# A change to a kernel

A Trainium2 kernel in raw Bass. Each change is traced through the code before it is run; then its result is given, and at the end why.

## The inputs

From the reference program:

~~~python
kernel_name = 'mk_adj_resnorm_d4_adj_512_94b99a'
~~~

The reference program's inputs, by name, type and shape:

~~~text
x: float32 [3327, 512]
adj: int32 [3327, 3327]
L0_gnn_W_self: float32 [512, 512]
L0_gnn_b_self: float32 [512]
L0_gnn_W_nb: float32 [512, 512]
L0_gnn_b_nb: float32 [512]
L0_gnn_W_comb: float32 [1024, 512]
L0_gnn_b_comb: float32 [512]
L1_gnn_W1: float32 [512, 512]
L1_gnn_b1: float32 [512]
L1_gnn_a1: float32 [512]
L1_gnn_a2: float32 [512]
L1_gnn_b2: float32 []
L2_gnn_W: float32 [8, 512, 64]
L2_gnn_a1: float32 [8, 64]
L2_gnn_a2: float32 [8, 64]
L3_gnn_W: float32 [8, 512, 64]
L3_gnn_a: float32 [8, 128]
~~~

## The kernel

This version passes the check below. Parts that the changes do not touch are left out, as marked.

~~~python
from contextlib import ExitStack
import concourse.bass as bass
from concourse import mybir
ALU = mybir.AluOpType
ACT = mybir.ActivationFunctionType
AX = mybir.AxisListType.X
F32 = mybir.dt.float32
BF16 = mybir.dt.bfloat16
F32R = mybir.dt.float32r
I32 = mybir.dt.int32
U8 = mybir.dt.uint8
RMAX = bass.bass_isa.ReduceOp.max
P = 128
BANK = 512
N = 3327
T = -(-N // P)
NP = T * P
LAST = N - (T - 1) * P
D = 512
C = D // P
# ... lines 21 to 25 left out
class Chain:
    def __init__(self, eng, sem):
        self.eng, self.sem, self.base, self.n = eng, sem, 0, 0
    def at(self, base):
        self.base, self.n = base, 0
    def link(self, ins):
        ins.then_inc(self.sem, 1)
        self.n += 1
        self.eng.wait_ge(self.sem, self.base + self.n)
def each_tile(eng, step):
    with eng.Fori(0, T // 2 - 1) as pair:
        for p in range(2):
            step(pair * 2 + p, p, 2)
    for p in range(2):
        step(T - 2 + p, p, 1 - p)
def row_tile(dram, t):
    return dram.rearrange("(t p) d -> t p d", p=P)[t]
def gnn_kernel(nc, x, adj, L0_gnn_W_self, L0_gnn_b_self, L0_gnn_W_nb, L0_gnn_b_nb, L0_gnn_W_comb, L0_gnn_b_comb,
               L1_gnn_W1, L1_gnn_b1, L1_gnn_a1, L1_gnn_a2, L1_gnn_b2, L2_gnn_W, L2_gnn_a1, L2_gnn_a2,
               L3_gnn_W, L3_gnn_a, out):
# ... lines 46 to 58 stand in the diff
        head = lambda w: w.rearrange("h d o -> d h o")
        layers = [
            dict(H=1, W=L1_gnn_W1, a1=L1_gnn_a1.rearrange("(h o) -> h o", h=1),
                 a2=L1_gnn_a2.rearrange("(h o) -> h o", h=1), b1=L1_gnn_b1, b2=L1_gnn_b2, elu=True),
            dict(H=8, W=head(L2_gnn_W), a1=L2_gnn_a1, a2=L2_gnn_a2, b1=None, b2=None, elu=True),
            dict(H=8, W=head(L3_gnn_W), a1=L3_gnn_a[:, 0:64], a2=L3_gnn_a[:, 64:128], b1=None, b2=None, elu=False),
        ]
        for n, layer in enumerate(layers, 1):
            with ExitStack() as whole:
                m.attention_state(nc, whole, f"L{n}", layer["H"])
                with ExitStack() as s:
                    project(nc, s, m, f"L{n}", layer)
                m.end_stage()
                with ExitStack() as s:
                    if layer["H"] == 1:
                        attend_one_head(nc, s, m, f"L{n}")
                    else:
                        attend_heads(nc, s, m, f"L{n}", layer["H"])
                m.end_stage()
                if layer["H"] > 1:
                    with ExitStack() as s:
                        finish_heads(nc, s, m, f"L{n}", layer["H"], layer["elu"], out if n == len(layers) else None)
                    m.end_stage()
class Memory:
# ... lines 83 to 89 stand in the diff
        self.stats = sb("stats", [P, T, 6], F32)
        self.y = dram("y_scratch", [NP, D])
        self.x = dram("x_scratch", [NP, D])
        self.self_part = dram("self_scratch", [NP, D])
        self.h = dram("h_scratch", [NP, D])
        self.rows = dram("r_scratch", [8, NP])
        self.num = dram("num_scratch", [T, 8, 64, P])
        self.den = dram("den_scratch", [T, 8, P])
        self.nc, self.stage_sems = nc, []
    def sem(self, name):
        self.stage_sems.append(self.nc.alloc_semaphore(name=name))
        return self.stage_sems[-1]
    def end_stage(self):
        self.nc.clear_and_free_semaphores(self.stage_sems)
        self.stage_sems = []
        self.nc.all_engine_barrier()
    def attention_state(self, nc, ctx, name, H):
        sb = lambda n, s, d: ctx.enter_context(nc.sbuf_tensor(f"{name}_{n}", s, d))
        self.u = sb("u", [P, H, T], F32)
        self.b = sb("b", [P, H, T], F32)
# ... lines 110 to 116 stand in the diff
        ps = lambda n, s: s2.enter_context(nc.psum_tensor(n, s, F32))
        space = m.zs[:].rearrange("p t s d -> p (t s d)").bitcast(F32)
        size = 2 * C * D
        w_in, wT, wc = (space[:, n * size:(n + 1) * size].rearrange("p (w c n) -> p w c n", w=2, c=C) for n in range(3))
        bias_col = sb("bias_col", [P, 2, C])
        bias_wide = sb("bias_wide", [P, 2, C, P])
        bias_comb = sb("bias_comb", [P, D])
        ones = sb("ones_row", [P, P])
# ... lines 125 to 133 stand in the diff
                sp.dma_start(w_in[:, 0], w_self.rearrange("(c p) n -> p c n", p=P)).then_inc(loaded, 16)
                sp.dma_start(w_in[:, 1], w_nb.rearrange("(c p) n -> p c n", p=P)).then_inc(loaded, 16)
                sp.dma_start(wc[:, 0], w_comb[0:D].rearrange("(c p) n -> p c n", p=P)).then_inc(loaded, 16)
                sp.dma_start(wc[:, 1], w_comb[D:2 * D].rearrange("(c p) n -> p c n", p=P)).then_inc(loaded, 16)
                with nc.allow_non_contiguous_dma("two small bias columns"):
                    sp.dma_start(bias_col[:, 0], b_self.rearrange("(c p) -> p c", p=P)).then_inc(loaded, 16)
                    sp.dma_start(bias_col[:, 1], b_nb.rearrange("(c p) -> p c", p=P)).then_inc(loaded, 16)
                sp.dma_start(bias_comb[:], b_comb.partition_broadcast(P)).then_inc(loaded, 16)
                sp.wait_ge(loaded, 7 * 16)
            @block.gpsimd
            def _(pool):
                nc.gpsimd.memset(m.ident[:], 0.0).then_inc(zeroed, 1)
                nc.gpsimd.memset(m.identb[:], 0.0).then_inc(zeroed, 1)
                pool.wait_ge(zeroed, 2)
                for t in (m.ident, m.identb):
                    nc.gpsimd.affine_select(out=t[:], in_=t[:], compare_op=ALU.not_equal, fill=1.0, base=0,
                                            pattern=[[-1, P]], channel_multiplier=1).then_inc(ident_ready, 1)
            @block.vector
            def _(dve):
                nc.vector.memset(ones[:], 1.0).then_inc(wide, 1)
                dve.wait_ge(wide, 1)
                dve.wait_ge(loaded, 7 * 16)
                for w in range(2):
                    for c in range(C):
# ... lines 158 to 165 stand in the diff
            def _(act):
# ... lines 167 to 172 stand in the diff
                pe.wait_ge(loaded, 7 * 16)
                for n in range(2 * C):
                    w, c = n // C, n % C
                    if n >= 2:
                        pe.wait_ge(copied, n - 1)
                    for k in range(C):
                        last = nc.tensor.transpose(pT[:, n % 2, k * P:(k + 1) * P],
                                                   w_in[:, w, k, c * P:(c + 1) * P], m.ident[:])
                    last.then_inc(transposed, 1)
                pe.wait_ge(copied, 2 * C)
                for n in range(2 * C):
                    w, k = n // C, n % C
                    if n >= 2:
                        pe.wait_ge(product_used, n - 1)
                    for c in range(C):
                        last = nc.tensor.matmul(pF[:, n % 2], wT[:, w, c, k * P:(k + 1) * P], wc[:, w, c],
                                                start=c == 0, stop=c == C - 1)
                    last.then_inc(product, 1)
                pe.wait_ge(wide, 2 * C + 1)
                for n in range(2 * C):
# ... lines 193 to 210 stand in the diff
        def _(sp):
            sp.wait_ge(cleared, 1)
            def load(t, p, left):
                sp.wait_ge(transposed, t + 1)
                if not left:
                    sp.dma_start(x_in[0:LAST, p], x[(T - 1) * P:N]).then_inc(x_here[p], 16)
                else:
                    full = x[0:(T - 1) * P].rearrange("(t p) d -> t p d", p=P)
                    sp.dma_start(x_in[:, p], full[t]).then_inc(x_here[p], 16)
            each_tile(sp, load)
        @block.gpsimd
        def _(pool):
            nc.gpsimd.memset(x_in[:], 0.0).then_inc(cleared, 1)
        @block.tensor
        def _(pe):
            def transposes(t, p):
                pe.wait_ge(x_here[p], (t - p) * 8 + 16)
                pe.wait_ge(xT_ready, t + 1)
                for c in range(C):
                    last = nc.tensor.transpose(pT[:, p, c * P:(c + 1) * P], x_in[:, p, c * P:(c + 1) * P], m.ident[:])
                last.then_inc(transposed, 1)
            def products(t, p, left):
                if left:
# ... lines 234 to 257 stand in the diff
                act.wait_ge(z_ready, t + 3)
                nc.scalar.activation(m.zs[:, t, 0], pZ[:, p], ACT.Copy).then_inc(z_top, 1)
                act.wait_ge(self_made, t + 3)
                act.dma_start(row_tile(m.self_part, t), self_out[:, p]).then_inc(stored[p], 16)
            copy_xT(0, 0)
            each_tile(act, step)
            for p in range(2):
                act.wait_ge(stored[p], 16 * (T // 2 + 1))
        @block.vector
        def _(dve):
            dve.sem_inc(self_made, 2)
            dve.sem_inc(pZ_read, 2)
# ... lines 270 to 276 stand in the diff
                nc.vector.tensor_tensor(self_out[:, p], pS[:, p], m.fold_bias[:], ALU.add).then_inc(self_made, 1)
                dve.wait_ge(z_top, t + 1)
                nc.vector.tensor_tensor(rest[:, p], pZ[:, p], m.zs[:, t, 0], ALU.subtract).then_inc(pZ_read, 1)
                dve.wait_ge(pZ_read, t + 3)
                own.link(nc.vector.tensor_copy(m.zs[:, t, 1], rest[:, p]))
                nc.vector.tensor_tensor(m.zs[:, t, 2], rest[:, p], m.zs[:, t, 1], ALU.subtract)
            each_tile(dve, step)
def aggregate(nc, ctx, m, x, adj):
    sb = lambda n, s, d=F32: ctx.enter_context(nc.sbuf_tensor(n, s, d))
    HALF = NP // 2
    GROUP = 8
    GROUPS = -(-T // GROUP)
    adj_in = sb("ag_adj", [P, 2, HALF], I32)
    masked = sb("ag_masked", [P, NP], BF16)
# ... lines 291 to 297 left out
    pT = ctx.enter_context(nc.psum_tensor("ag_pT", [P, GROUPS, GROUP, P], BF16))
    pA = ctx.enter_context(nc.psum_tensor("ag_pA", [P, 2, BANK], F32))
    adj_here = [m.sem(f"ag_adj_here{h}") for h in range(2)]
    cleared, adj_masked, transposed, maskT_ready, stored_mask, aggregated, pA_read, rows_here, rows_used, y_ready, \
        y_stored, chain = (m.sem("ag_" + n) for n in (
            "cleared", "adj_masked", "transposed", "maskT_ready", "stored_mask", "aggregated", "pA_read", "rows_here",
            "rows_used", "y_ready", "y_stored", "chain"))
    with nc.Block() as block:
        @block.sync
        def _(sp):
            sp.wait_ge(cleared, 2)
            def load(t, p, left):
                for h in range(2):
                    cols = HALF if h == 0 else N - HALF
                    sp.wait_ge(adj_masked, t * 2 + h + 1)
                    if not left:
                        sp.dma_start(adj_in[0:LAST, h, 0:cols], adj[(T - 1) * P:N, h * HALF:h * HALF + cols])\
                          .then_inc(adj_here[h], 16)
                    else:
                        full = adj[0:(T - 1) * P].rearrange("(t p) j -> t p j", p=P)
# ... lines 318 to 321 left out
        def _(pool):
            pool.memset(x_in[:], 0.0).then_inc(cleared, 1)
            def step(t, p, left):
                pool.wait_ge(maskT_ready, (t + 2) * GROUPS)
                nc.gpsimd.tensor_copy(m.mask[:, :, bass.ts(t, P)], maskT[:, p]).then_inc(stored_mask, 1)
# ... lines 327 to 329 left out
        def _(act):
            act.wait_ge(cleared, 2)
            def rows(t, left):
                act.wait_ge(rows_used, t + 1)
                if not left:
# ... lines 335 to 339 left out
            def copies(t, p):
                act.wait_ge(aggregated, t + 1)
                act.wait_ge(stored_mask, t + 1)
                for g in range(GROUPS):
                    k = min(GROUP, T - g * GROUP)
                    act.wait_ge(transposed, t * GROUPS + g + 1)
                    nc.scalar.activation(maskT[:, p, g * GROUP:g * GROUP + k], pT[:, g, 0:k],
                                         ACT.Copy).then_inc(maskT_ready, 1)
# ... lines 348 to 358 left out
        def _(pe):
            def transposes(t, p):
                for g in range(GROUPS):
# ... lines 362 to 365 left out
                    for c in range(k):
                        last = nc.tensor.transpose(pT[:, g, c], masked[:, bass.ts(g * GROUP + c, P)], m.identb[:])
                    last.then_inc(transposed, 1)
            def step(t, p, left):
# ... lines 370 to 373 left out
                for j in range(T):
                    for part in range(3):
                        last = nc.tensor.matmul(pA[:, p], maskT[:, p, j], m.zs[:, j, part],
                                                start=j == 0 and part == 0, stop=j == T - 1 and part == 2)
                last.then_inc(aggregated, 1)
# ... lines 379 to 382 left out
        def _(dve):
            own = Chain(dve, chain)
            nc.vector.memset(adj_in[:], 0).then_inc(cleared, 1)
# ... lines 386 to 389 left out
            def mask_rows(t):
                if not isinstance(t, int) or t > 0:
                    dve.wait_ge(transposed, t * GROUPS)
                for h in range(2):
                    dve.wait_ge(adj_here[h], (t + 1) * 16)
                    nc.vector.tensor_scalar(masked[:, h * HALF:(h + 1) * HALF], adj_in[:, h], 0.0, 0.0, ALU.is_gt,
                                            ALU.add, accum_out=degree[:, t, h:h + 1]).then_inc(adj_masked, 1)
            def step(t, p, left):
                if left >= 2:
                    mask_rows(t + 2)
                own.at(t * 5)
                dve.wait_ge(adj_masked, t * 2 + 4)
                own.link(nc.vector.tensor_tensor(small[:, 0:1], degree[:, t, 0:1], degree[:, t, 1:2], ALU.add))
                own.link(nc.vector.tensor_scalar(m.empty[:, bass.ts(t, 1)], small[:, 0:1], 0.0, None, ALU.is_equal))
# ... lines 404 to 407 left out
                nc.vector.scalar_tensor_tensor(out=part[:], in0=pA[:, p], scalar=small[:, 1:2], in1=self_in[:],
                                               op0=ALU.mult, op1=ALU.add).then_inc(pA_read, 1)
# ... lines 410 to 419 left out
def load_moments(nc, dve, own, m, mean, rstd, work, std_ready):
# ... lines 421 to 423 left out
    own.link(v.tensor_tensor(work[:], st[:, :, 1], st[:, :, 4], ALU.subtract))
    own.link(v.tensor_scalar(mean[:], mean[:], 0.5, None, ALU.mult))
    own.link(v.tensor_scalar(work[:], work[:], 0.5, None, ALU.mult))
    own.link(v.tensor_tensor(work[:], work[:], work[:], ALU.mult))
    own.link(v.tensor_tensor(rstd[:], st[:, :, 2], st[:, :, 5], ALU.add))
    own.link(v.tensor_scalar(rstd[:], rstd[:], 1.0 / D, EPS, ALU.mult, ALU.add))
    own.link(v.tensor_tensor(work[:], work[:], rstd[:], ALU.add))
    std_ready(work)
MOMENT_LINKS = 8
def project(nc, ctx, m, name, layer):
    H, b1, b2 = layer["H"], layer["b1"], layer["b2"]
    O = D // H
    PARTS = 2 if H > 1 else 1
    ROWS = H * T // PARTS
    sb = lambda n, s, d=F32: ctx.enter_context(nc.sbuf_tensor(f"{name}p_{n}", s, d))
    ps = lambda n, s: ctx.enter_context(nc.psum_tensor(f"{name}p_{n}", s, F32))
    W = sb("W", [P, C, D])
    a1, a2 = sb("a1", [P, H, O]), sb("a2", [P, H, O])
# ... lines 442 to 448 stand in the diff
    f1, f2, R = sb("f1", [P, H, T]), sb("f2", [P, H, T]), sb("R", [P, H, T])
    f2_top, f2_max = sb("f2_top", [P, H]), sb("f2_max", [P, H])
    mean, rstd, shift, work = (sb(n, [P, T]) for n in ("mean", "rstd", "shift", "work"))
    over_n = sb("over_n", [P, P])
    rT = sb("rT", [P, 2, P])
    pT, pH = ps("pT", [P, 2, BANK]), ps("pH", [P, 2, BANK])
    pR, pM = ps("pR", [P, 2, BANK]), ps("pM", [P, BANK])
# ... lines 456 to 473 stand in the diff
                sp.dma_start(b1_wide[:], b1.partition_broadcast(P)).then_inc(loaded, 16)
                sp.dma_start(b2_wide[:], b2.partition_broadcast(P)).then_inc(loaded, 16)
            def load(t, p, left):
                sp.wait_ge(x_ready, t + 1)
                sp.dma_start(y_in[:, p], row_tile(m.y, t)).then_inc(y_here[p], 16)
            each_tile(sp, load)
            for q in range(PARTS):
                sp.wait_ge(rows_out, q + 1)
                heads = m.rows[q * (H // PARTS):(q + 1) * (H // PARTS)]
                sp.dma_start(heads.rearrange("h (t p) -> (h t) p", p=P), rT[0:ROWS, q]).then_inc(rows_stored, 16)
            sp.wait_ge(rows_stored, 16 * PARTS)
        @block.gpsimd
        def _(pool):
            own = Chain(pool, summed)
            nc.gpsimd.memset(h_sum[:], 0.0).then_inc(sum_start, 1)
            pool.wait_ge(sum_start, 1)
            def step(t, p, left):
                pool.wait_ge(h_ready, t + 3)
                own.at(t + 2)
                rows = P if left else LAST
                own.link(nc.gpsimd.tensor_tensor(h_sum[0:rows], h_sum[0:rows], h_out[0:rows, p], ALU.add))
            each_tile(pool, step)
            pool.wait_ge(tops, 1)
            nc.gpsimd.partition_all_reduce(f2_max[:], f2_top[:], P, RMAX).then_inc(maxed, 1)
        @block.tensor
        def _(pe):
            def transposes(t, p):
                pe.wait_ge(x_ready, t + 3)
                pe.wait_ge(xT_ready, t + 1)
                for c in range(C):
                    last = nc.tensor.transpose(pT[:, p, c * P:(c + 1) * P], x_out[:, p, c * P:(c + 1) * P], m.ident[:])
                last.then_inc(transposed, 1)
# ... lines 506 to 519 stand in the diff
            pe.wait_ge(exps, 3)
            flat = R[:].rearrange("p h t -> p (h t)")
            for q in range(PARTS):
# ... lines 523 to 531 stand in the diff
                act.wait_ge(x_stored[p], (t - p) * 8 + 16)
                nc.scalar.activation(x_out[:, p], y_in[:, p], ACT.Identity, scale=rstd[:, bass.ts(t, 1)],
                                     bias=shift[:, bass.ts(t, 1)]).then_inc(x_ready, 1)
                act.wait_ge(x_ready, t + 3)
                act.dma_start(row_tile(m.x, t), x_out[:, p]).then_inc(x_stored[p], 16)
# ... lines 537 to 543 stand in the diff
                if b1 is None:
                    act.wait_ge(projected, t + 3)
                    act.wait_ge(f_done, t * 2 + 2)
                    act.wait_ge(summed, t + 1)
                    act.wait_ge(h_stored[p], (t - p) * 8 + 16)
                    nc.scalar.activation(h_out[:, p], pH[:, p], ACT.Copy).then_inc(h_ready, 1)
                if left >= 2:
                    copy_xT(t + 2, p)
                act.wait_ge(h_ready, t + 3)
                act.dma_start(row_tile(m.h, t), h_out[:, p]).then_inc(h_stored[p], 16)
            act.wait_ge(moments_ready, 1)
            for t in range(2):
                normalise(t, t)
            for t in range(2):
                copy_xT(t, t)
# ... lines 559 to 562 left out
            for n, t in enumerate((m.b, m.u, R)):
                act.wait_ge(args, n + 1)
                nc.scalar.activation(t[:, 0:H], t[:, 0:H], ACT.Exp).then_inc(exps, 1)
        @block.vector
        def _(dve):
            v = nc.vector
            own = Chain(dve, chain)
            own.link(v.memset(over_n[:], 1.0 / N))
            dve.sem_inc(x_ready, 2)
            dve.sem_inc(projected, 2)
            dve.sem_inc(transposed, 2)
            dve.sem_inc(h_ready, 2)
            dve.sem_inc(f_done, 4)
            dve.sem_inc(summed, 2)
            for p in range(2):
                dve.sem_inc(x_stored[p], 16)
                dve.sem_inc(h_stored[p], 16)
            def std(w):
                dve.sem_inc(var_ready, 1)
            load_moments(nc, dve, own, m, mean, rstd, work, std)
            dve.wait_ge(std_ready, 1)
# ... lines 584 to 608 stand in the diff
            wide = lambda a: a[:].rearrange("p (h o) -> p h o", o=1).broadcast_to([P, H, T])
            own.link(v.tensor_tensor(f2[:], f2[:], wide(f2_max), ALU.subtract))
            v.tensor_scalar(m.b[:, 0:H], f2[:], B_SHIFT, None, ALU.add).then_inc(args, 1)
            v.tensor_scalar(m.u[:, 0:H], f2[:], -(1 - SLOPE), -U_SHIFT, ALU.mult, ALU.add).then_inc(args, 1)
            own.link(v.tensor_tensor(f1[:], f1[:], wide(f2_max), ALU.add))
            if b2 is not None:
                own.link(v.tensor_scalar(f1[:], f1[:], b2_wide[:], None, ALU.add))
            own.link(v.tensor_scalar(f1[:], f1[:], 1 - SLOPE, -U_SHIFT, ALU.mult, ALU.add))
            v.tensor_scalar(R[:], f1[:], R_TOP, None, ALU.min).then_inc(args, 1)
            dve.wait_ge(meaned, 1)
            v.tensor_copy(m.mean_h[:], pM[:])
            for q in range(PARTS):
                dve.wait_ge(rowsT, q + 1)
                v.tensor_copy(rT[0:ROWS, q], pR[0:ROWS, q, 0:P]).then_inc(rows_out, 1)
class Finish:
    def __init__(self, nc, sb, m, name, elu):
# ... lines 625 to 630 left out
        self.x_here = [m.sem(f"{name}_x_here{p}") for p in range(2)]
        self.y_stored = [m.sem(f"{name}_y_stored{p}") for p in range(2)]
        self.shared, self.negated, self.exped, self.y_ready, self.acc_read, self.chain, self.chain2 = (
            m.sem(f"{name}_{n}") for n in ("shared", "negated", "exped", "y_ready", "acc_read", "chain", "chain2"))
    def start(self, dve):
# ... lines 636 to 638 left out
        self.own, self.own2 = Chain(dve, self.chain), Chain(dve, self.chain2)
# ... lines 640 to 655 left out
    def divide(self, dve, t, p, den, pieces):
        v, m, own, share = self.nc.vector, self.m, self.own, self.share[:, p]
        own.at(t * 2)
        heads = den.shape[1]
        own.link(v.tensor_scalar(self.rden[:, 0:heads], den, m.empty[:, bass.ts(t, 1)], None, ALU.add))
        own.link(v.reciprocal(self.rden[:, 0:heads], self.rden[:, 0:heads]))
        if heads == 1:
            for to, num in pieces:
                last = v.tensor_scalar(share[:, to], num, self.rden[:, 0:1], None, ALU.mult)
        else:
            r = self.rden[:, 0:heads].rearrange("p (h o) -> p h o", o=1).broadcast_to([P, heads, D // heads])
            last = v.tensor_tensor(share.rearrange("p (h o) -> p h o", h=heads),
                                   pieces.rearrange("p (h o) -> p h o", h=heads), r, ALU.mult)
        last.then_inc(self.acc_read, 1)
        dve.wait_ge(self.acc_read, t + 3)
        v.scalar_tensor_tensor(out=share, in0=m.mean_h[:], scalar=m.empty[:, bass.ts(t, 1)], in1=share,
                               op0=ALU.mult, op1=ALU.add).then_inc(self.shared, 1)
    def residual(self, dve, t, p):
        v, m, own, share, neg = self.nc.vector, self.m, self.own2, self.share[:, p], self.neg[:, p]
# ... lines 675 to 688 left out
def attend_one_head(nc, ctx, m, name):
    sb = lambda n, s, d=F32: ctx.enter_context(nc.sbuf_tensor(f"{name}a_{n}", s, d))
    W = 2 * P
    CH = T // 2
    HALF = D // 2
    R = sb("R", [P, 2, W])
# ... lines 695 to 697 left out
    w_high = sb("w_high", [P, 2, W], F32R)
    w_low = sb("w_low", [P, 2, W], F32R)
# ... lines 700 to 702 left out
    acc = ctx.enter_context(nc.psum_tensor(f"{name}a_acc", [P, 2, 2, 2, BANK], F32))
    v_here, r_here, x_here, y_stored = ([m.sem(f"{name}a_{n}{p}") for p in range(2)] for n in (
        "v_here", "r_here", "x_here", "y_stored"))
    b_cut, v_cut, v_ready, w_ready, high_ready, low_ready, w_used, dens, scaled, shared, negated, exped, lifted, y_ready, \
        counted = (m.sem(f"{name}a_{n}") for n in (
# ... lines 708 to 716 left out
    with nc.Block() as block:
        @block.sync
        def _(sp):
            def load_R(c, cp):
                sp.dma_start(R[:, cp], m.rows[0][bass.ts(c, W)].partition_broadcast(P)).then_inc(r_here[cp], 16)
# ... lines 722 to 739 left out
        def _(act):
            def cut_values(j):
                act.wait_ge(v_here[j % 2], (j // 2 + 1) * 16)
                nc.scalar.activation(V_high[:, j, 0:D], rows[:, j % 2], ACT.Copy, scale=m.b[:, 0, j:j + 1]).then_inc(v_cut, 1)
            def cut_weights(c, j):
                act.wait_ge(w_ready, c * T + j + 1)
                act.wait_ge(w_used, c * T + j + 1)
                nc.scalar.activation(w_high[:, j % 2], weights[:, j % 2], ACT.Copy).then_inc(high_ready, 1)
# ... lines 748 to 757 left out
            def chunk(c, cp):
                for j in range(T):
                    cut_weights(c, j)
                    for i in range(2):
                        t, at = (c - 1) * 2 + i, j - 11 * i
# ... lines 763 to 768 left out
            act.sem_inc(high_ready, 2)
# ... lines 770 to 782 left out
        def _(pe):
            def chunk(c, cp, first=False):
                pe.wait_ge(lifted, c * 2)
                for j in range(T):
                    if first:
                        pe.wait_ge(v_ready, j + 3)
                    for part, w_part, ready in ((0, w_high, high_ready), (1, w_low, low_ready)):
                        pe.wait_ge(ready, c * T + j + 3)
                        for i in range(2):
                            w = w_part[:, j % 2, i * P:(i + 1) * P]
                            for values in (V_high, V_low)[:2 - part]:
# ... lines 794 to 796 left out
                                last = nc.tensor.matmul(acc[:, cp, i, 1, 0:HALF + 2], w, values[:, j, HALF:D + 2],
                                                        start=starts, stop=ends)
                    last.then_inc(w_used, 1)
# ... lines 800 to 804 left out
        def _(dve):
# ... lines 806 to 815 left out
            v.tensor_tensor(V_low[:, :, D:D + 2], b, V_high[:, :, D:D + 2].bitcast(F32), ALU.subtract).then_inc(b_cut, 1)
            def make(c, cp, j):
                if j == 0:
                    dve.wait_ge(r_here[cp], (c - cp) * 8 + 16)
                dve.wait_ge(high_ready, c * T + j + 1)
                dve.wait_ge(low_ready, c * T + j + 1)
                v.scalar_tensor_tensor(out=weights[:, j % 2], in0=R[:, cp], scalar=m.u[:, 0, j:j + 1],
                                       in1=m.mask[:, j, bass.ts(c, W)], op0=ALU.max, op1=ALU.mult).then_inc(w_ready, 1)
            def cut_weights(c, j):
                dve.wait_ge(high_ready, c * T + j + 3)
                dve.wait_ge(w_used, c * T + j + 1)
                v.tensor_tensor(w_low[:, j % 2], weights[:, j % 2], w_high[:, j % 2].bitcast(F32),
                                ALU.subtract).then_inc(low_ready, 1)
            def cut_values(j):
                dve.wait_ge(v_cut, j + 1)
                v.scalar_tensor_tensor(out=V_low[:, j, 0:D], in0=rows[:, j % 2], scalar=m.b[:, 0, j:j + 1],
                                       in1=V_high[:, j, 0:D].bitcast(F32), op0=ALU.mult,
                                       op1=ALU.subtract).then_inc(v_ready, 1)
# ... lines 834 to 839 left out
            def scale(t, cp, i):
                dve.wait_ge(dens, t * 2 + 2)
                v.tensor_scalar(share(cp, i), share(cp, i), rden[:, i:i + 1], None, ALU.mult).then_inc(scaled, 1)
            def mean(t, cp, i):
                dve.wait_ge(scaled, t + 1)
                v.scalar_tensor_tensor(out=share(cp, i), in0=halves(m.mean_h[:]), scalar=m.empty[:, bass.ts(t, 1)],
                                       in1=share(cp, i), op0=ALU.mult, op1=ALU.add).then_inc(shared, 1)
# ... lines 847 to 876 left out
def attend_heads(nc, ctx, m, name, H):
    O = D // H
    PER, PICK = 5, (1, 3)
    GROUPS = T // PER
    split = [PER * g + q for g in range(GROUPS) for q in PICK]
    HALF, BANKS, RING = NP // 2, 4, 4
    WIDTH = HALF // BANKS
    UNITS = 2 * H
    sb = lambda n, s, d=F32: ctx.enter_context(nc.sbuf_tensor(f"{name}a_{n}", s, d))
    R = sb("R", [P, 2, HALF])
# ... lines 887 to 890 left out
    w_high = sb("w_high", [P, 2, HALF], F32R)
    w_low = sb("w_low", [P, 2, HALF], F32R)
    sums = sb("sums", [P, HALF])
    acc = ctx.enter_context(nc.psum_tensor(f"{name}a_acc", [P, 2, BANKS, BANK], F32))
    r_here = [m.sem(f"{name}a_r_here{p}") for p in range(2)]
    v_here = [m.sem(f"{name}a_v_here{p}") for p in range(2)]
    v_scaled, v_cut, v_ready, w_ready, w_used, high_ready, low_ready, evacuated, stored = (
        m.sem(f"{name}a_{n}") for n in ("v_scaled", "v_cut", "v_ready", "w_ready", "w_used", "high_ready", "low_ready",
# ... lines 899 to 910 left out
    with nc.Block() as block:
# ... lines 912 to 923 left out
        def _(pool):
            with pool.Fori(0, H // 2) as pair:
                for hp in range(2):
                    for q in range(len(PICK)):
                        whole, high, low = cut_parts(hp, q)
                        pool.wait_ge(v_cut, (pair * 2 + hp) * len(PICK) + q + 1)
                        nc.gpsimd.tensor_tensor(low, whole, high.bitcast(F32), ALU.subtract).then_inc(v_ready, 1)
        @block.vector
        def _(dve):
            dve.sem_inc(w_ready, 2 * T)
            def unit(n, h, half, hp):
                def cut(j):
                    s = split.index(j)
                    dve.wait_ge(high_ready, n * len(split) + s + 1)
                    nc.vector.tensor_tensor(w_low[:, s % 2], weights[:, (half * T + j) % RING],
                                            w_high[:, s % 2].bitcast(F32), ALU.subtract).then_inc(low_ready, 1)
                dve.wait_ge(r_here[half], h * 16 + 16)
                for j in range(T):
                    dve.wait_ge(w_used, (n + 4) * T + j + 1 - RING)
                    nc.vector.scalar_tensor_tensor(out=weights[:, (half * T + j) % RING], in0=R[:, half],
                                                   scalar=m.u[:, h, j:j + 1],
                                                   in1=m.mask[:, j, half * HALF:(half + 1) * HALF],
                                                   op0=ALU.max, op1=ALU.mult).then_inc(w_ready, 1)
# ... lines 947 to 950 left out
        def _(pe):
            pe.sem_inc(w_used, 4 * T)
            def unit(n, h, half, hp):
# ... lines 954 to 956 left out
                for j in range(T):
# ... lines 958 to 965 left out
                    for v, w in products:
                        for k in range(BANKS):
                            last = nc.tensor.matmul(acc[0:O + 1, half, k, 0:WIDTH], v, w[:, k * WIDTH:(k + 1) * WIDTH],
                                                    start=j == 0, stop=j == T - 1)
                    last.then_inc(w_used, 1)
            each_unit(pe, unit)
        @block.scalar
        def _(act):
            act.sem_inc(evacuated, 2 * BANKS)
            act.sem_inc(stored, 32)
            def evacuate(n, h, half):
                act.wait_ge(stored, n * 32 + 32)
                act.wait_ge(w_used, (n + 5) * T)
                for k in range(BANKS):
                    nc.scalar.activation(sums[0:O + 1, k * WIDTH:(k + 1) * WIDTH], acc[0:O + 1, half, k, 0:WIDTH],
                                         ACT.Copy).then_inc(evacuated, 1)
# ... lines 982 to 985 left out
            def scale_values(h, hp, tiles):
                for j in tiles:
                    if j == 0:
                        act.wait_ge(v_here[hp], (h - hp) * 8 + 16)
                        nc.scalar.activation(V[:, hp, :, O:O + 1], m.b[:, h].rearrange("p (t o) -> p t o", o=1),
                                             ACT.Copy).then_inc(v_scaled, 1)
                    nc.scalar.activation(V[:, hp, j, 0:O], V[:, hp, j, 0:O], ACT.Copy,
                                         scale=m.b[:, h, j:j + 1]).then_inc(v_scaled, 1)
            def cut_values(h, hp):
                act.wait_ge(v_scaled, (h + 1) * (T + 1))
                for q in range(len(PICK)):
                    whole, high, _ = cut_parts(hp, q)
                    nc.scalar.activation(high, whole, ACT.Copy).then_inc(v_cut, 1)
            def unit(n, h, half, hp):
                first, last = isinstance(n, int) and n == 0, isinstance(n, int) and n == UNITS - 1
                for s, j in enumerate(split):
# ... lines 1002 to 1010 left out
                    nc.scalar.activation(w_high[:, s % 2], weights[:, (half * T + j) % RING], ACT.Copy).then_inc(high_ready, 1)
# ... lines 1012 to 1021 left out
def finish_heads(nc, ctx, m, name, H, elu, out):
    O = D // H
    sb = lambda n, s, d=F32: ctx.enter_context(nc.sbuf_tensor(f"{name}f_{n}", s, d))
# ... lines 1025 to 1033 left out
    here = [m.sem(f"{name}f_here{p}") for p in range(2)]
    out_stored = [m.sem(f"{name}f_out_stored{p}") for p in range(2)]
    turned, halves, var_ready, std_ready, normal, chain3 = (m.sem(f"{name}f_{n}") for n in (
        "turned", "halves", "var_ready", "std_ready", "normal", "chain3"))
    with nc.Block() as block:
# ... lines 1039 to 1048 left out
        def _(pe):
            pe.sem_inc(turned, 2)
            def turn(t, p, left):
# ... lines 1052 to 1055 left out
                nc.tensor.transpose(pD[:, p, 0:H], den[:, p], m.ident[0:H, 0:H]).then_inc(turned, 1)
            each_tile(pe, turn)
        @block.scalar
        def _(act):
            def step(t, p, left):
# ... lines 1061 to 1065 left out
                act.wait_ge(var_ready, t + 1)
                nc.scalar.activation(std[:, p:p + 1], std[:, p:p + 1], ACT.Sqrt).then_inc(std_ready, 1)
# ... lines 1068 to 1080 left out
        def _(dve):
# ... lines 1082 to 1092 left out
            def variance(t, p):
                st, one = m.stats[:, t], slice(p, p + 1)
                v.tensor_tensor(mean[:, one], st[:, 1:2], st[:, 4:5], ALU.add).then_inc(halves, 1)
                v.tensor_tensor(spread[:, one], st[:, 1:2], st[:, 4:5], ALU.subtract).then_inc(halves, 1)
                v.tensor_tensor(squares[:, one], st[:, 2:3], st[:, 5:6], ALU.add).then_inc(halves, 1)
                dve.wait_ge(halves, t * 6 + 3)
                v.tensor_scalar(mean[:, one], mean[:, one], 0.5, None, ALU.mult).then_inc(halves, 1)
                v.scalar_tensor_tensor(out=spread[:, one], in0=spread[:, one], scalar=0.25, in1=spread[:, one],
                                       op0=ALU.mult, op1=ALU.mult).then_inc(halves, 1)
                v.tensor_scalar(squares[:, one], squares[:, one], 1.0 / D, EPS, ALU.mult, ALU.add).then_inc(halves, 1)
                dve.wait_ge(halves, t * 6 + 6)
                v.tensor_tensor(std[:, one], squares[:, one], spread[:, one], ALU.add).then_inc(var_ready, 1)
            def normalise(t, p):
                own.at(t)
                dve.wait_ge(std_ready, t + 1)
                own.link(v.reciprocal(rstd[:, p:p + 1], std[:, p:p + 1]))
                dve.wait_ge(out_stored[p], (t - p) * 8 + 16)
                v.tensor_scalar(x_out[:, p], fin.y[:, p], mean[:, p:p + 1], rstd[:, p:p + 1], ALU.subtract,
                                ALU.mult).then_inc(normal, 1)
# ... lines 1112 to 1127 left out
def kernel(**inputs):
# ... lines 1129 to 1133 left out
    arrays, args = {}, []
    for name in _INS:
        a = _np.ascontiguousarray(inputs[name]).reshape(_np.shape(inputs[name]) or (1,))
        arrays[f"in_{name}"] = a
        args.append(nc.dram_tensor(f"in_{name}", a.shape, _mybir.dt.from_np(a.dtype), kind="ExternalInput").ap())
# ... lines 1139 to 1142 left out
~~~

## The check

Each version is built for the chip and then run in the instruction-level simulator with its race detector on. The run must end, and the outputs must be finite and agree with the reference within bounds. A version can fail by a data race, a semaphore race, a deadlock, NaN or inf, wrong values, a read of memory that it has not written, or a refusal by the build. The simulator fills memory that was never written with NaN and refuses most reads of bytes that still belong to an earlier tile.

## Change 1, to the kernel above

~~~diff
--- before.py
+++ after.py
@@ -46,13 +46,14 @@
     with ExitStack() as ctx:
         m = Memory(nc, ctx)
         with ExitStack() as first:
-            m.zs = first.enter_context(nc.sbuf_tensor("zs", [P, T, 3, D], BF16))
+            m.zs = first.enter_context(nc.sbuf_tensor("zs", [P, T, 3, D], BF16, side="right"))
             with ExitStack() as s:
                 fold_weights(nc, s, m, L0_gnn_W_self, L0_gnn_b_self, L0_gnn_W_nb, L0_gnn_b_nb,
                              L0_gnn_W_comb, L0_gnn_b_comb)
                 m.end_stage()
                 project_input(nc, s, m, x)
             m.end_stage()
+            m.mask = ctx.enter_context(nc.sbuf_tensor("mask", [P, T, NP], U8))
             with ExitStack() as s:
                 aggregate(nc, s, m, x, adj)
             m.end_stage()
@@ -83,7 +84,6 @@
     def __init__(self, nc, ctx):
         sb = lambda n, s, d: ctx.enter_context(nc.sbuf_tensor(n, s, d))
         dram = lambda n, s: nc.dram_tensor(n, s, F32, kind="Internal").ap()
-        self.mask = sb("mask", [P, T, NP], U8)
         self.ident = sb("ident", [P, P], F32)
         self.identb = sb("identb", [P, P], BF16)
         self.empty = sb("empty", [P, T], F32)
@@ -110,7 +110,7 @@
         self.mean_h = sb("mean_h", [P, D], F32)
 def fold_weights(nc, ctx, m, w_self, b_self, w_nb, b_nb, w_comb, b_comb):
     sb = lambda n, s, d=F32: ctx.enter_context(nc.sbuf_tensor(n, s, d))
-    m.fold = sb("fold", [P, 2, C, D])
+    m.fold_high, m.fold_low = (sb(n, [P, 2, C, D], F32R) for n in ("fold_high", "fold_low"))
     m.fold_bias = sb("fold_bias", [P, D])
     with ExitStack() as s2:
         sb = lambda n, s, d=F32: s2.enter_context(nc.sbuf_tensor(n, s, d))
@@ -125,9 +125,9 @@
         pT = ps("pT", [P, 2, BANK])
         pF = ps("pF", [P, 2, BANK])
         pB = ps("pB", [P, BANK])
-        loaded, zeroed, ident_ready, wide, transposed, copied, product, product_used, bias_done, done = (
+        loaded, zeroed, ident_ready, wide, transposed, copied, product, high_done, product_used, bias_done, done = (
             m.sem("fw_" + n) for n in ("loaded", "zeroed", "ident", "wide", "transposed", "copied", "product",
-                                       "product_used", "bias_done", "done"))
+                                       "high_done", "product_used", "bias_done", "done"))
         with nc.Block() as block:
             @block.sync
             def _(sp):
@@ -158,8 +158,9 @@
                         nc.vector.tensor_scalar(bias_wide[:, w, c], ones[:], bias_col[:, w, c:c + 1], None,
                                                 ALU.mult).then_inc(wide, 1)
                 for n in range(2 * C):
-                    dve.wait_ge(product, n + 1)
-                    nc.vector.tensor_copy(m.fold[:, n // C, n % C], pF[:, n % 2]).then_inc(product_used, 1)
+                    dve.wait_ge(high_done, n + 1)
+                    nc.vector.tensor_tensor(m.fold_low[:, n // C, n % C], pF[:, n % 2],
+                                            m.fold_high[:, n // C, n % C].bitcast(F32), ALU.subtract).then_inc(product_used, 1)
                 dve.wait_ge(bias_done, 1)
                 nc.vector.tensor_tensor(m.fold_bias[:], pB[:], bias_comb[:], ALU.add).then_inc(done, 1)
             @block.scalar
@@ -167,6 +168,9 @@
                 for n in range(2 * C):
                     act.wait_ge(transposed, n + 1)
                     nc.scalar.activation(wT[:, n // C, n % C], pT[:, n % 2], ACT.Copy).then_inc(copied, 1)
+                for n in range(2 * C):
+                    act.wait_ge(product, n + 1)
+                    nc.scalar.activation(m.fold_high[:, n // C, n % C], pF[:, n % 2], ACT.Copy).then_inc(high_done, 1)
             @block.tensor
             def _(pe):
                 pe.wait_ge(ident_ready, 2)
@@ -193,18 +197,24 @@
                     last = nc.tensor.matmul(pB[:], bias_wide[:, n // C, n % C], wc[:, n // C, n % C],
                                             start=n == 0, stop=n == 2 * C - 1)
                 last.then_inc(bias_done, 1)
+def product_in_parts(nc, out, xT_high, xT_low, w_high, w_low):
+    parts = [(xT_high, w_high), (xT_high, w_low), (xT_low, w_high)]
+    for n, (a, w) in enumerate(parts):
+        for c in range(C):
+            last = nc.tensor.matmul(out, a[:, c], w[:, c], start=n == 0 and c == 0, stop=n == 2 and c == C - 1)
+    return last
 def project_input(nc, ctx, m, x):
     sb = lambda n, s, d=F32: ctx.enter_context(nc.sbuf_tensor(n, s, d))
     ps = lambda n, s: ctx.enter_context(nc.psum_tensor(n, s, F32))
     x_in = sb("pi_x", [P, 2, D])
-    xT = sb("pi_xT", [P, 2, C, P])
+    xT_high, xT_low = sb("pi_xT_high", [P, 2, C, P], F32R), sb("pi_xT_low", [P, 2, C, P], F32R)
     self_out = sb("pi_self", [P, 2, D])
     rest = sb("pi_rest", [P, 2, D])
     pT, pS, pZ = ps("pi_pT", [P, 2, BANK]), ps("pi_pS", [P, 2, BANK]), ps("pi_pZ", [P, 2, BANK])
     x_here = [m.sem(f"pi_x_here{p}") for p in range(2)]
     stored = [m.sem(f"pi_stored{p}") for p in range(2)]
-    cleared, transposed, xT_ready, self_ready, self_made, z_ready, z_top, pZ_read, chain = (
-        m.sem("pi_" + n) for n in ("cleared", "transposed", "xT_ready", "self_ready", "self_made", "z_ready", "z_top",
+    cleared, transposed, high_ready, xT_ready, self_ready, self_made, z_ready, z_top, pZ_read, chain = (
+        m.sem("pi_" + n) for n in ("cleared", "transposed", "high_ready", "xT_ready", "self_ready", "self_made", "z_ready", "z_top",
                                    "pZ_read", "chain"))
     with nc.Block() as block:
         @block.sync
@@ -234,24 +244,21 @@
                     transposes(t + 1, 1 - p)
                 pe.wait_ge(xT_ready, t + 3)
                 pe.wait_ge(self_made, t + 1)
-                for c in range(C):
-                    last = nc.tensor.matmul(pS[:, p], xT[:, p, c], m.fold[:, 0, c], start=c == 0, stop=c == C - 1)
-                last.then_inc(self_ready, 1)
+                product_in_parts(nc, pS[:, p], xT_high[:, p], xT_low[:, p], m.fold_high[:, 0], m.fold_low[:, 0])\
+                    .then_inc(self_ready, 1)
                 pe.wait_ge(pZ_read, t + 1)
-                for c in range(C):
-                    last = nc.tensor.matmul(pZ[:, p], xT[:, p, c], m.fold[:, 1, c], start=c == 0, stop=c == C - 1)
-                last.then_inc(z_ready, 1)
+                product_in_parts(nc, pZ[:, p], xT_high[:, p], xT_low[:, p], m.fold_high[:, 1], m.fold_low[:, 1])\
+                    .then_inc(z_ready, 1)
             pe.sem_inc(transposed, 2)
             pe.sem_inc(z_ready, 2)
             transposes(0, 0)
             each_tile(pe, products)
         @block.scalar
         def _(act):
-            act.sem_inc(xT_ready, 2)
             def copy_xT(t, p):
                 act.wait_ge(transposed, t + 3)
                 act.wait_ge(z_ready, t + 1)
-                nc.scalar.activation(xT[:, p].rearrange("p c i -> p (c i)"), pT[:, p], ACT.Copy).then_inc(xT_ready, 1)
+                nc.scalar.activation(xT_high[:, p].rearrange("p c i -> p (c i)"), pT[:, p], ACT.Copy).then_inc(high_ready, 1)
             def step(t, p, left):
                 if left:
                     copy_xT(t + 1, 1 - p)
@@ -270,7 +277,15 @@
             for p in range(2):
                 dve.sem_inc(stored[p], 16)
             own = Chain(dve, chain)
+            dve.sem_inc(xT_ready, 2)
+            def cut_xT(t, p):
+                dve.wait_ge(high_ready, t + 1)
+                flat = lambda a: a[:, p].rearrange("p c i -> p (c i)")
+                nc.vector.tensor_tensor(flat(xT_low), pT[:, p], flat(xT_high).bitcast(F32), ALU.subtract).then_inc(xT_ready, 1)
+            cut_xT(0, 0)
             def step(t, p, left):
+                if left:
+                    cut_xT(t + 1, 1 - p)
                 own.at(t)
                 dve.wait_ge(self_ready, t + 1)
                 dve.wait_ge(stored[p], (t - p) * 8 + 16)
@@ -442,7 +457,8 @@
     b1_wide = sb("b1", [P, D])
     b2_wide = sb("b2", [P, 1])
     y_in, x_out = sb("y", [P, 2, D]), sb("x", [P, 2, D])
-    xT = sb("xT", [P, 2, C, P])
+    W_high, W_low = sb("W_high", [P, C, D], F32R), sb("W_low", [P, C, D], F32R)
+    xT_high, xT_low = sb("xT_high", [P, 2, C, P], F32R), sb("xT_low", [P, 2, C, P], F32R)
     h_out = sb("h", [P, 2, D])
     prod = sb("prod", [P, 2, D])
     h_sum = sb("h_sum", [P, D])
@@ -456,18 +472,18 @@
     y_here = [m.sem(f"{name}p_y_here{p}") for p in range(2)]
     x_stored = [m.sem(f"{name}p_x_stored{p}") for p in range(2)]
     h_stored = [m.sem(f"{name}p_h_stored{p}") for p in range(2)]
-    loaded, var_ready, std_ready, moments_ready, x_ready, transposed, xT_ready, projected, h_ready, f_done, summed, sum_start, \
-        tops, maxed, args, exps, rowsT, rows_out, rows_stored, meaned, chain = (m.sem(f"{name}p_{n}") for n in (
-            "loaded", "var_ready", "std_ready", "moments_ready", "x_ready", "transposed", "xT_ready", "projected", "h_ready", "f_done",
-            "summed", "sum_start", "tops", "maxed", "args", "exps", "rowsT", "rows_out", "rows_stored", "meaned",
+    W_here, loaded, W_cut, W_ready, var_ready, std_ready, moments_ready, x_ready, transposed, high_ready, xT_ready, projected, \
+        h_ready, f_done, summed, sum_start, tops, maxed, args, exps, rowsT, rows_out, rows_stored, meaned, chain = (m.sem(f"{name}p_{n}") for n in (
+            "W_here", "loaded", "W_cut", "W_ready", "var_ready", "std_ready", "moments_ready", "x_ready", "transposed",
+            "high_ready", "xT_ready", "projected", "h_ready", "f_done", "summed", "sum_start", "tops", "maxed", "args", "exps", "rowsT", "rows_out", "rows_stored", "meaned",
             "chain"))
-    n_loads = C + 2 + (2 if b1 is not None else 0)
+    n_loads = 2 + (2 if b1 is not None else 0)
     with nc.Block() as block:
         @block.sync
         def _(sp):
             for c in range(C):
                 sp.dma_start(W[:, c].rearrange("p (h o) -> p h o", h=H) if H > 1 else W[:, c],
-                             layer["W"][c * P:(c + 1) * P]).then_inc(loaded, 16)
+                             layer["W"][c * P:(c + 1) * P]).then_inc(W_here, 16)
             sp.dma_start(a1[:], layer["a1"].partition_broadcast(P)).then_inc(loaded, 16)
             sp.dma_start(a2[:], layer["a2"].partition_broadcast(P)).then_inc(loaded, 16)
             if b1 is not None:
@@ -506,14 +522,12 @@
             def step(t, p, left):
                 pe.wait_ge(xT_ready, t + 3)
                 pe.wait_ge(h_ready, t + 1)
-                for c in range(C):
-                    last = nc.tensor.matmul(pH[:, p], xT[:, p, c], W[:, c], start=c == 0, stop=c == C - 1)
-                last.then_inc(projected, 1)
+                product_in_parts(nc, pH[:, p], xT_high[:, p], xT_low[:, p], W_high, W_low).then_inc(projected, 1)
                 if left >= 2:
                     transposes(t + 2, p)
-            pe.wait_ge(loaded, 16 * n_loads)
             transposes(0, 0)
             transposes(1, 1)
+            pe.wait_ge(W_ready, 1)
             each_tile(pe, step)
             pe.wait_ge(summed, T + 2)
             nc.tensor.matmul(pM[:], over_n[:], h_sum[:], start=True, stop=True).then_inc(meaned, 1)
@@ -523,9 +537,10 @@
                 nc.tensor.transpose(pR[0:ROWS, q, 0:P], flat[:, q * ROWS:(q + 1) * ROWS], m.ident[:]).then_inc(rowsT, 1)
         @block.scalar
         def _(act):
-            act.sem_inc(xT_ready, 2)
             act.wait_ge(var_ready, 1)
             nc.scalar.activation(work[:], work[:], ACT.Sqrt).then_inc(std_ready, 1)
+            act.wait_ge(W_here, C * 16)
+            nc.scalar.activation(W_high[:], W[:], ACT.Copy).then_inc(W_cut, 1)
             def normalise(t, p):
                 act.wait_ge(y_here[p], (t - p) * 8 + 16)
                 act.wait_ge(transposed, t + 1)
@@ -537,7 +552,7 @@
             def copy_xT(t, p):
                 act.wait_ge(transposed, t + 3)
                 act.wait_ge(projected, t + 1)
-                nc.scalar.activation(xT[:, p].rearrange("p c i -> p (c i)"), pT[:, p], ACT.Copy).then_inc(xT_ready, 1)
+                nc.scalar.activation(xT_high[:, p].rearrange("p c i -> p (c i)"), pT[:, p], ACT.Copy).then_inc(high_ready, 1)
             def step(t, p, left):
                 if left >= 2:
                     normalise(t + 2, p)
@@ -584,25 +599,41 @@
             own.link(v.reciprocal(rstd[:], work[:]))
             v.scalar_tensor_tensor(out=shift[:], in0=mean[:], scalar=-1.0, in1=rstd[:], op0=ALU.mult,
                                    op1=ALU.mult).then_inc(moments_ready, 1)
+            dve.sem_inc(xT_ready, 2)
+            dve.wait_ge(W_cut, 1)
+            v.tensor_tensor(W_low[:], W[:], W_high[:].bitcast(F32), ALU.subtract).then_inc(W_ready, 1)
+            before = MOMENT_LINKS + 2
+            def cut_xT(t, p):
+                dve.wait_ge(high_ready, t + 1)
+                flat = lambda a: a[:, p].rearrange("p c i -> p (c i)")
+                v.tensor_tensor(flat(xT_low), pT[:, p], flat(xT_high).bitcast(F32), ALU.subtract).then_inc(xT_ready, 1)
+            for t in range(2):
+                cut_xT(t, t)
             dve.wait_ge(loaded, 16 * n_loads)
-            before = MOMENT_LINKS + 2
             def step(t, p, left):
                 if b1 is not None:
                     dve.wait_ge(projected, t + 3)
                     dve.wait_ge(summed, t + 1)
                     dve.wait_ge(h_stored[p], (t - p) * 8 + 16)
                     v.tensor_tensor(h_out[:, p], pH[:, p], b1_wide[:], ALU.add).then_inc(h_ready, 1)
+                if left >= 2:
+                    cut_xT(t + 2, p)
                 dve.wait_ge(h_ready, t + 3)
                 own.at(t * 2 + before)
                 flat = lambda a: a[:].rearrange("p h o -> p (h o)")
                 dve.wait_ge(f_done, t * 2 + 4)
+                if H == 1:
+                    for n, (a, f) in enumerate(((a1, f1), (a2, f2))):
+                        v.scalar_tensor_tensor(out=prod[:, n], in0=h_out[:, p], scalar=1.0, in1=flat(a), op0=ALU.mult,
+                                               op1=ALU.mult, accum_out=f[:, 0, bass.ts(t, 1)]).then_inc(f_done, 1)
+                    return
                 own.link(v.tensor_tensor(prod[:, 0], h_out[:, p], flat(a1), ALU.mult))
                 own.link(v.tensor_tensor(prod[:, 1], h_out[:, p], flat(a2), ALU.mult))
                 for n, f in enumerate((f1, f2)):
                     v.tensor_reduce(f[:, :, t], prod[:, n].rearrange("p (h o) -> p h o", h=H), AX,
                                     ALU.add).then_inc(f_done, 1)
             each_tile(dve, step)
-            own.at(T * 2 + before)
+            own.at((T * 2 if H > 1 else 0) + before)
             dve.wait_ge(f_done, 2 * T + 4)
             v.tensor_reduce(f2_top[:], f2[:], AX, ALU.max).then_inc(tops, 1)
             dve.wait_ge(maxed, 1)
~~~

### Trace

1. Hunks in order.
- `zs` moves to `side="right"`; `m.mask` ([P, 26, 3328] U8) is allocated on `ctx` after `project_input` instead of in `Memory`.
- `fold` becomes `fold_high`, `fold_low` (F32R); new semaphore `high_done`; ScalarE copies `pF` to `fold_high`, VectorE writes `fold_low = pF - fold_high`.
- New `product_in_parts`: 12 matmuls, high·high, high·low, low·high.
- `project_input`: `xT` becomes `xT_high`, `xT_low`; new `high_ready`; the seed of `xT_ready` moves to VectorE; new `cut_xT`.
- `project`: `W_high`, `W_low`, `xT_high`, `xT_low`; new `W_here`, `W_cut`, `W_ready`, `high_ready`; `n_loads` loses C; TensorE waits on `W_ready`; `cut_xT`; for H == 1 a fused product with `accum_out`; the final chain base changes.
Constants: T = 26, NP = 3328, C = 4.

2. Allocation. `mask` enters `ctx` while `first` is open, after `s` has closed. On the left only the `Memory` tensors are live then, and `zs` (79872 B) is on the right, so each side frees in stack order. In `aggregate` and later, `mask` (86528 B) is live as before. During folding `mask` is absent while `fold` grows from 16384 to 32768 B and `xT` by 4096 B: a net shrink. `project` grows by 2 × 8192 + 4096 B, at a stage without `zs`. Who writes `mask` first? `nc.gpsimd.tensor_copy(m.mask[:, :, bass.ts(t, P)], maskT[:, p])` covers all 26 column blocks, after `m.end_stage()` and its barrier. The reused bytes are therefore ordered.

3. `fold_weights`, `pF`. ScalarE reads `pF[:, n % 2]` after `product ≥ n + 1`. VectorE reads the same bank after `high_done ≥ n + 1`, so the two never overlap on one bank; the Trainium skill (PSUM — Partial Sum Buffer) counts even two readers of a bank as a collision. TensorE rewrites bank n % 2 after `product_used ≥ n - 1`: n = 2 needs 1, VectorE's read of n = 0, itself behind ScalarE's. At n = 7 it needs 6, the read of n = 5, same bank. ScalarE's 8 `wT` copies come first, and TensorE's products wait `copied ≥ 8`, so no cycle forms. The subtract has one PSUM input. ScalarE and VectorE writing F32R follows `w_high` and `w_low` in ops and dtypes, though here the source `pF` is in PSUM, and both matmul operands in `product_in_parts` are F32R. The output is 512 columns, one bank.

4. `product_in_parts`: `start` at n = 0, c = 0 and `stop` at n = 2, c = 3, one group per bank. The increment sits on the last matmul, and matmuls complete in program order per the same page. The omitted low·low term is second order in the rounding residue.

5. `project_input`. `high_ready` has no seed; copy t makes it t + 1, and `cut_xT(t)` waits `t + 1`. `xT_ready` is seeded 2, cut t makes it t + 3; products wait `t + 3`. `transposes(t)` waits `xT_ready ≥ t + 1`, cut t − 2, the last reader of `pT[:, p]`. Is `xT_low[:, p]` overwritten under the products of t − 2? `copy_xT(t)` waits `z_ready ≥ t + 1`, the `pZ` product of t − 2 (seed 2), and the cut follows that copy. Is `xT_high` overwritten under cut t − 2? The products of t − 2 waited on that cut, which closes it.
Progress: TensorE T0, T1, products 0; ScalarE copy 0, copy 1 (`transposed ≥ 4`, `z_ready ≥ 2`), `zs` 0; VectorE cut 0, cut 1, step 0. At t = 10: cut 11 needs copy 11, which needs T11 and `z_ready ≥ 12` (products 9); T11 needs cut 9. All are earlier. With `left` 1 at t = 24 tile 25 is cut; at t = 25 none. The seed comes before cut 0 on VectorE, and the first waiter, `xT_ready ≥ 1`, only guards an unused bank.

6. `project`, loads. `W_here` receives 4 × 16 = 64 and ScalarE waits `C * 16`, the full total. `loaded` receives a1, a2 and, for L1, b1, b2: 64 or 32, equal to `16 * n_loads`. The removed `pe.wait_ge(loaded, ...)` guarded `W`; TensorE now reads `W_high`, `W_low` after `W_ready`, which follows `W_cut`, which follows `W_here`. VectorE's read of `W` is behind the same chain. ScalarE order: Sqrt, W copy, `moments_ready`. VectorE order: `var_ready`, `std_ready`, `moments_ready`, then `W_cut`. `W_cut` needs nothing later from VectorE.

7. `project`, tile loop. TensorE: T0, T1, then step t is product t and T(t + 2). T(t + 2) waits `xT_ready ≥ t + 3`, cut t. `copy_xT(t + 2)` waits `transposed ≥ t + 5` and `projected ≥ t + 3`, product t, so both `xT` halves of slot p are free. For L1, VectorE step t makes `h_out`, then cut t + 2, which needs ScalarE step t: `normalise(t + 2)`, T(t + 2), copy. ScalarE waits `h_ready ≥ t + 3` only after that copy, and the `h_out` write precedes the cut. For H = 8, ScalarE step t waits `f_done ≥ 2t + 2` (step t − 2 of VectorE) and `summed ≥ t + 1`, then copies t + 2; VectorE step t waits for that copy, having finished step t − 1. Product t needs cut t, made in step t − 2. `left >= 2` holds for t = 0..23, giving cuts 2..25. The loop closes at every trip.

8. The H == 1 branch. `f_done` is seeded 4 and gains 2 a tile; `dve.wait_ge(f_done, t * 2 + 4)` is all of tile t − 1, ordering the rewrite of `prod[:, n]`. `h_out[:, p]` is read after `h_ready ≥ t + 3`. Its rewrite at t + 2 comes after step t + 1's wait `f_done ≥ 2t + 6`, which covers both reads of tile t. `accum_out=f[:, 0, bass.ts(t, 1)]` is [P, 1], one column a tile, all 26 written; the final wait is 56 = 4 + 52. `op1=ALU.mult` is the elementwise product with `flat(a)`. Which operation does the accumulator apply, and does it start fresh? The Trainium skill does not say for this instruction; the evident intent is a sum per instruction. Both SBUF inputs start at partition 0. The column offset is register-held inside `Fori`; the same holds for `degree[:, t, h:h + 1]`, but on another instruction, so this stays open as a small risk.

9. Chain count. `over_n` gives 1 link, `load_moments` 8 (7 printed, the lines 421 to 423 are left out), the reciprocal 1: `before` = 10. With H == 1 the loop adds none, so `own.at(10)` makes the next link wait 11, matching. With H = 8 the base is 52 + 10.

10. Weighing. No count disagrees and no cycle appears. The riskiest new access is VectorE's read of `pT[:, p]` beside ScalarE's copy and TensorE's next transpose, closed by `dve.wait_ge(high_ready, t + 1)` and `pe.wait_ge(xT_ready, t + 1)`. What remains possible is a refusal or wrong sum at the fused accumulator, or a complaint on `side="right"`. The forecast is a pass.

Verdict before the run: it passes the check (chance of passing: 80 in 100).

### Result

The version passed the check.

## Why change 1 passed

A near version read memory that it had not written, or went out of bounds:

~~~text
RuntimeError: Attempt to read data for sbuf tensor zs (id: 25) accessed memory that's potentially conflicting with
  - zs_made (line 48, 
~~~

From that version to this one:

~~~diff
--- before.py
+++ after.py
@@ -46,21 +46,16 @@
     with ExitStack() as ctx:
         m = Memory(nc, ctx)
-        z_parts = lambda stack, name: stack.enter_context(nc.sbuf_tensor(name, [P, T, 3, D], BF16))
-        with ExitStack() as s:
-            m.fold_high, m.fold_low = (s.enter_context(nc.sbuf_tensor(n, [P, 2, C, D], F32R)) for n in (
-                "fold_high", "fold_low"))
-            rest_of_mask = T * NP - 2 * (2 * C * D * 4)
-            s.enter_context(nc.sbuf_tensor("until_mask_end", [P, rest_of_mask], U8))
-            m.zs = z_parts(s, "zs_made")
-            fold_weights(nc, s, m, L0_gnn_W_self, L0_gnn_b_self, L0_gnn_W_nb, L0_gnn_b_nb,
-                         L0_gnn_W_comb, L0_gnn_b_comb)
+        with ExitStack() as first:
+            m.zs = first.enter_context(nc.sbuf_tensor("zs", [P, T, 3, D], BF16, side="right"))
+            with ExitStack() as s:
+                fold_weights(nc, s, m, L0_gnn_W_self, L0_gnn_b_self, L0_gnn_W_nb, L0_gnn_b_nb,
+                             L0_gnn_W_comb, L0_gnn_b_comb)
+                m.end_stage()
+                project_input(nc, s, m, x)
             m.end_stage()
-            project_input(nc, s, m, x)
-        m.end_stage()
-        m.mask = ctx.enter_context(nc.sbuf_tensor("mask", [P, T, NP], U8))
-        with ExitStack() as s:
-            m.zs = z_parts(s, "zs")
-            aggregate(nc, s, m, x, adj)
-        m.end_stage()
+            m.mask = ctx.enter_context(nc.sbuf_tensor("mask", [P, T, NP], U8))
+            with ExitStack() as s:
+                aggregate(nc, s, m, x, adj)
+            m.end_stage()
         head = lambda w: w.rearrange("h d o -> d h o")
         layers = [
@@ -116,4 +111,5 @@
 def fold_weights(nc, ctx, m, w_self, b_self, w_nb, b_nb, w_comb, b_comb):
     sb = lambda n, s, d=F32: ctx.enter_context(nc.sbuf_tensor(n, s, d))
+    m.fold_high, m.fold_low = (sb(n, [P, 2, C, D], F32R) for n in ("fold_high", "fold_low"))
     m.fold_bias = sb("fold_bias", [P, D])
     with ExitStack() as s2:
~~~

The fragile place is the lifetime of `zs`. `project_input` writes `m.zs[:, t, 0..2]` and `aggregate` reads `m.zs[:, j, part]`, while `mask` (86528 B) is now allocated between the two stages and must outlive `zs`. The line `first.enter_context(nc.sbuf_tensor("zs", ..., side="right"))` keeps one tensor live across both stages. Its 79872 B sit on the other side, so `mask` can enter `ctx` while `first` is open.

The near version wrote into `zs_made`, freed it, and after `mask` allocated a new tensor with `z_parts(s, "zs")`. The padding `until_mask_end`, 86528 − 32768 = 53760 B, was meant to make both start at the same address. No printed line of that version writes the tensor named `zs`; the writes of `project_input` went to `zs_made`. The message names the pair: a read of `zs` conflicting with `zs_made`. The reading instruction is not named; it is likely the `pA` matmul on `m.zs[:, j, part]`.

The deciding rule comes from the check and its message, not from a skill page: for most reads, bytes read under a name must have been written under that name, and bytes that still belong to an earlier tensor are refused even at a matching address. Whether the aliasing would give right values on a chip is not run.

The trace in hindsight. The forecast was right. Step 2 held the deciding line, but it argued from stack order and the first writer of `mask`; it never said that `zs` must stay one tensor from `project_input` to `aggregate`. Step 10 ranked `pT[:, p]` as riskiest, while the near failure lay at `zs`. Step 9 rested on left-out lines for the eighth link, backed by `MOMENT_LINKS = 8`, and step 8 guessed that the accumulator sums afresh per instruction. The result settles that the build accepts `side="right"` and the register-offset `accum_out`, and that the simulator's sums agree with the reference. The accumulator's behaviour on the chip is not run.

To carry over. When a change reorders SBUF allocations around a buffer that one stage writes and a later stage reads, check that a single allocation stays open across both stages. Most reads of a second tensor placed on the same bytes under a new name are refused by the simulator until those bytes have been written under that name.
